# A change to a kernel

A Trainium2 kernel in raw Bass for eight cores. Each change is traced through the code before it is run; then its result is given, and at the end why.

## The inputs

From the reference program:

~~~python
kernel_name = 'mk_decoder_preln_d2_seqx_r8_a4bdd4'
~~~

The reference program's inputs, by name, type and shape, before any split over the cores:

~~~text
x: float32 [128, 64, 128]
ctx_1024: float32 [128, 64, 128]
mask_BxSxS2_ff0: float32 [128, 64, 64]
L0_attn_Wq: float32 [128, 128]
L0_attn_bq: float32 [128]
L0_attn_Wk: float32 [128, 128]
L0_attn_bk: float32 [128]
L0_attn_Wv: float32 [128, 128]
L0_attn_bv: float32 [128]
L0_attn_Wo: float32 [128, 128]
L0_attn_bo: float32 [128]
L0_attn_phase: float32 [16, 3]
L0_attn_threshold: float32 []
L0_attn_temperature: float32 []
L0_ffn_gate_w: float32 [8, 128]
L0_ffn_gate_b: float32 [8]
L0_ffn_w1: float32 [8, 256, 128]
L0_ffn_b1: float32 [8, 256]
L0_ffn_w3: float32 [8, 256, 128]
L0_ffn_b3: float32 [8, 256]
L0_ffn_w2: float32 [8, 128, 128]
L0_ffn_b2: float32 [8, 128]
L0_ffn_sw1: float32 [256, 128]
L0_ffn_sb1: float32 [256]
L0_ffn_sw3: float32 [256, 128]
L0_ffn_sb3: float32 [256]
L0_ffn_sw2: float32 [128, 128]
L0_ffn_sb2: float32 [128]
L1_attn_basis_w: float32 [64, 128]
L1_attn_core: float32 [64, 64]
L1_attn_head_residual: float32 [16, 64, 64]
L1_attn_v_w: float32 [128, 128]
L1_attn_v_b: float32 [128]
L1_attn_o_w: float32 [128, 128]
L1_attn_o_b: float32 [128]
L1_xattn_ln_g: float32 [128]
L1_xattn_ln_b: float32 [128]
L1_xattn_cln_g: float32 [128]
L1_xattn_cln_b: float32 [128]
L1_xattn_Wq: float32 [128, 1024]
L1_xattn_Wkv: float32 [128, 128]
L1_xattn_Wout: float32 [1024, 128]
L1_xattn_W1: float32 [128, 1024]
L1_xattn_W2: float32 [512, 128]
L1_ffn_w12: float32 [8, 512, 128]
L1_ffn_w3: float32 [8, 128, 256]
L1_ffn_gate_w: float32 [8, 128]
~~~

## The kernel

This version passes the check below. Parts that the changes do not touch are left out, as marked.

~~~python
import math
from contextlib import ExitStack, contextmanager
import concourse.bass as bass
from concourse import mybir
F32 = mybir.dt.float32
F32R = mybir.dt.float32r
ALU = mybir.AluOpType
ACT = mybir.ActivationFunctionType
AX = mybir.AxisListType
CORES = 8
WHOLE_BATCH, S, D = 128, 64, 128
B = WHOLE_BATCH // CORES
TOK = B * S
P = 128
TILE = 2 * S
NT = TOK // TILE
# ... lines 17 to 33 left out
def phase(nc, name):
    taken = []
    with ExitStack() as ctx:
# ... lines 37 to 39 left out
        def sems(*parts):
            return [sem(part) for part in parts]
# ... lines 42 to 47 left out
        yield sb, ps, sem, sems, open_block
# ... lines 49 to 54 left out
    def then(instruction, before=False):
# ... lines 56 to 74 left out
def layer_norm(sb, sems, name, n, twice=False):
# ... lines 76 to 78 left out
    stats_done, moments_done, inverting, shift_done, power_set, apart_dve, apart_pool = sems(*(
        f"{name}_{x}" for x in ("stats_done", "moments_done", "inverting", "shift_done", "power_set", "apart_dve", "apart_pool")))
# ... lines 81 to 84 left out
    def measure(dve, rows, i):
# ... lines 86 to 89 left out
        apart(dve, apart_dve)
# ... lines 91 to 93 left out
    def invert(pool, i):
        at = slice(i * n, (i + 1) * n)
        start, then = chain_of(pool, inverting, STEPS, apart_pool)
        start(i)
        pool.wait_ge(moments_done, i + 1)
        apart(pool, apart_pool)
# ... lines 100 to 107 left out
    def invert_first(pool):
        at = slice(0, n)
        start, then = chain_of(pool, inverting, STEPS, apart_pool)
        start(0)
        pool.wait_ge(moments_done, 1)
        apart(pool, apart_pool)
# ... lines 114 to 131 left out
def first_layer(nc, io, kept, early):
    with phase(nc, "one") as (sb, ps, sem, sems, open_block):
        HP, W = H // 2, HD + 1
        E, EX, Y, R, RING, UP_RING = 8, 9, 10, 3, 5, 6
# ... lines 136 to 142 left out
        x, q_all, vblock, scored, e, bias = kept.x, early.q_all, early.vblock, early.scored, early.e, early.bias
# ... lines 144 to 175 left out
        xnT, xnT_high, xnT_low = kept.xnT, kept.xnT_high, kept.xnT_low
        LR = S
        basis, core, core_t = (kept.latent_w[:, n:n + w] for n, w in ((0, D), (D, LR), (D + LR, LR)))
        heads = kept.latent_w[:, D + 2 * LR:].rearrange("r (h s) -> r h s", s=LR)
# ... lines 180 to 183 left out
        bank = ps("bank", [P, 8, ST])
        S_BANK, PT_BANK, O_BANK, T_BANK, Q_BANK, K_BANK = 0, 2, 4, 5, 6, 7
        Y_BANK, R_BANK = Q_BANK, K_BANK
        H_BANK, EXPERT_BANK, FRONT_BANK, C_BANK = 0, 5, 7, O_BANK
        s_ps = bank[:, S_BANK:S_BANK + 2, :].rearrange("p b t -> p (b t)")
        pt_ps = bank[:, PT_BANK:PT_BANK + 2, :].rearrange("p b t -> p (b t)")
        o_ps = bank[:, O_BANK, 0:HP * 2 * W].rearrange("p (h w) -> p h w", w=W)
        norm_set_up, norm_measure, norm_invert, norm_apply, norm_invert_first, norm_shift_first = layer_norm(sb, sems, "ln", JT)
        cross_set_up, cross_measure, cross_invert, cross_apply, *_ = layer_norm(sb, sems, "cln", 1)
        expert_set_up, expert_measure, expert_invert, expert_apply, *_ = layer_norm(sb, sems, "eln", 1)
        next_set_up, next_measure, next_invert, next_apply, *_ = layer_norm(sb, sems, "nln", JT // 2)
        x_in = [sem(f"x_in{s}") for s in range(NT // JT)]
        tpms_in, project_in, down_in, moe_in, ctx_in = sems("tpms_in", "project_in", "down_in", "moe_in", "ctx_in")
        up_in = [sem(f"up_in{g}") for g in range(EX // R)]
        step, angles_done, sines, cleared = sems("step", "angles_done", "sines", "cleared")
        warm_set, warmed, bound_ready, factors_ready, mask_done, bias_ready, xn_dve = sems(
            "warm_set", "warmed", "bound_ready", "factors_ready", "mask_done", "bias_ready", "xn_dve")
        xn_ready, t_done, xnT_ready, q_done, q_ready, k_done, k_ready, v_done, values_dve, values_act, spread_dve, spread_act, \
            spread_pool, bias_scaled = sems(
                "xn_ready", "t_done", "xnT_ready", "q_done", "q_ready", "k_done", "k_ready", "v_done", "values_dve",
                "values_act", "spread_dve", "spread_act", "spread_pool", "bias_scaled")
        s_done, added_bias, topped, shifted_ready, e_ready, pt_done, pt_ready, o_done, inverted, out_ready = sems(
            "s_done", "added_bias", "topped", "shifted_ready", "e_ready", "pt_done", "pt_ready", "o_done", "inverted", "out_ready")
        wide_ready, brow_done, brow_ready, rows_biased, squared, r_ready, r_done, rT_ready, ao_done, aoT_ready, y_done, x1_ready, \
            crossed_ready, multiplied, x2_ready = sems(
                "wide_ready", "brow_done", "brow_ready", "rows_biased", "squared", "r_ready", "r_done", "rT_ready", "ao_done",
                "aoT_ready", "y_done", "x1_ready", "crossed_ready", "multiplied", "x2_ready")
        rows_ready, front_done, front_high, front_ready, front_low, logits_done, route, exped, cw_set, cw_ready, c_done, c_ready = sems(
            "rows_ready", "front_done", "front_high", "front_ready", "front_low", "logits_done", "route", "exped", "cw_set",
            "cw_ready", "c_done", "c_ready")
        up_high_ready, up_low_ready, h_done, first_ready, product_ready, gate_clamped, linear_clamped, gated_ready, hidden_ready, expert_done, weighed_ready, added = sems(
                "up_high_ready", "up_low_ready", "h_done", "first_ready", "product_ready", "gate_clamped", "linear_clamped",
                "gated_ready", "hidden_ready", "expert_done", "weighed_ready", "added")
        next_in, latent_in, latent_step, latent_done, w_high_ready, w_low_ready, next_ready, next_done, next_high, next_rows, next_low, \
# ... lines 218 to 224 stand in the diff
        BY_VECTOR = range(2, JT)
        scale = HD ** -0.5
        BODY, LATER, ADD_LATER = 11, 3, 4
        LOGITS = (BODY, BODY + 5)
        MIX = (BODY + 4, BODY + EX + 4)
        BY_DVE, BY_ACT, BY_POOL = (range(0, 2), range(2, 3), range(0, 2), range(2, 3)), \
            (range(3, 4), range(4, 5), range(3, 4), range(4, 5)), (range(5, 6), range(6, HP), range(5, 6), range(6, HP))
        COMBINE, LATENT, NEXT, ASK = 2, BODY + 9, BODY + EX + ADD_LATER, BODY + 2 * EX
        NEXT_BANK, LATENT_STEPS = FRONT_BANK, 8
        half = lambda s: slice(s * ST, (s + 1) * ST)
        tile = lambda i: slice(i * TILE, (i + 1) * TILE)
        by_head = lambda t: t.rearrange("p (h k) -> p h k", k=S)
        wide = lambda t: t[:, :, None].broadcast_to([P, JT, E])
        late = lambda tick, fn: ((tick, JT + 1, fn), (tick + JT + 2, NT - JT - 1, lambda k: fn(JT + 1 + k)))
        def values_of(s, c):
            copy = slice(c * S, (c + 1) * S)
            products = bank[copy, PT_BANK, :].rearrange("p (t g d) -> p t g d", g=HP, d=HD)
            return vblock[copy, s * B // 2:(s + 1) * B // 2, :, c * W:c * W + HD], products
        def output_of(m):
            s, ei = divmod(m, EX)
            return s * Y + ei + (ei >= BIASED)
        def outputs_with(m):
# ... lines 247 to 257 left out
        def _(sp):
# ... lines 259 to 261 left out
            sp.dma_start(project_w[:, :], io["project_w"][:, :]).then_inc(project_in, 16)
            sp.dma_start(x[:, JT:NT, :], rows[:, JT:NT, :]).then_inc(x_in[1], 16)
            sp.dma_start(kept.latent_w[:, :], io["latent_w"][:, :]).then_inc(latent_in, 16)
            for dst, src in ((r_memory[:, :], io["ctxT"][:, :]), (decay[:, :], io["decay"][:, :])):
                sp.dma_start(dst, src).then_inc(ctx_in, 16)
            for dst, src in ((gate[:, :], io["gate0_T"][:, :]), (not_first[:, :], io["not_first"][:, :]),
                             (gate_b[:, :], io["gate0_b"].partition_broadcast(P)), (up_b[:, :, :], io["up0_b"][:, :, :]),
                             (down_b[0:EX, :], io["down0_b"][:, :])):
                sp.dma_start(dst, src).then_inc(moe_in, 16)
            for g in range(EX // R):
                if g >= UP_RING // R:
                    sp.wait_ge(up_low_ready, (g + 1) * R - UP_RING)
                at = g * R % UP_RING
                sp.dma_start(up[:, at:at + R, :, :], io["up0"][:, g * R:(g + 1) * R, :, :]).then_inc(up_in[g], 16)
            for spread in (spread_dve, spread_act, spread_pool):
                sp.wait_ge(spread, 4)
            sp.dma_start(down, io["down0"][:, :, :]).then_inc(down_in, 16)
            attention_used(sp)
            sp.dma_start(kept.weights[:, :], io["second_w"][:, :]).then_inc(next_in, 16)
        @block.gpsimd
        def _(pool):
            norm_set_up(pool)
# ... lines 284 to 289 stand in the diff
                last = pool.memset(vblock[c * S:(c + 1) * S, :, :, c * W + HD:c * W + W], 1.0)
            last.then_inc(cleared, 1)
            pool.wait_ge(cleared, 2)
            pool.memset(cw[:, :, 0:1], 1 / ALPHA).then_inc(cw_set, 1)
            norm_invert_first(pool)
            norm_invert(pool, 1)
            def spread_keys(step):
                s = step // 2
                pool.wait_ge(k_ready, s + 1)
                apart(pool, apart_pool)
                for h in BY_POOL[step]:
                    last = pool.tensor_scalar(kblock[:, h, half(s)], k_all[:, half(s)], head_mask[:, h:h + 1], 0.0, ALU.mult, ALU.add)
                last.then_inc(spread_pool, 1)
            def shift(i):
                pool.wait_ge(topped, i + 1)
                apart(pool, apart_pool)
                pool.tensor_tensor(by_head(scored[:, i % 2, :]), by_head(scored[:, i % 2, :]),
                                   top[:, i % 2, :, None].broadcast_to([P, H, S]), ALU.subtract).then_inc(shifted_ready, 1)
            def bias_rows(s):
                pool.wait_ge(brow_ready, 1)
                apart(pool, apart_pool)
                pool.wait_ge(xn_ready, s + 1)
                apart(pool, apart_pool)
                if s == 0:
                    pool.wait_ge(xn_dve, 1)
                    apart(pool, apart_pool)
                rows = x[:, s * JT:(s + 1) * JT, :]
                pool.tensor_tensor(rows, rows, brow[:, None, :].broadcast_to([P, JT, D]), ALU.add).then_inc(rows_biased, 1)
            def part_rows(i):
                pool.wait_ge(front_high, i + 1)
                apart(pool, apart_pool)
                pool.wait_ge(front_ready, i + 1)
                apart(pool, apart_pool)
                pool.tensor_tensor(xnT_low[:, tile(i)], xnT[:, tile(i)], xnT_high[:, tile(i)].bitcast(F32), ALU.subtract)\
                    .then_inc(front_low, 1)
            def add(m):
                for n in outputs_with(m):
                    pool.wait_ge(weighed_ready, n + 1)
                    apart(pool, apart_pool)
# ... lines 329 to 331 left out
            sums = kept.sums[:, :].rearrange("p (h s) -> p h s", s=LR)
            mean, by_half = kept.mean[:, :], lambda hf: heads[:, hf * HP:(hf + 1) * HP, :]
# ... lines 334 to 352 left out
            at_ticks(pool, (7 + JT - 1, 1, lambda _: part_rows(JT - 1)), (6, NT, lambda i: expert_invert(pool, i)),
                     (1, 2, lambda k: spread_keys(2 + k)), (0, NT, shift),
                     (4, NT, lambda i: cross_invert(pool, i)), *late(7, lambda i: i == JT - 1 or part_rows(i)),
                     *each((3, 6), bias_rows), (BODY + ADD_LATER, 2 * EX - LAST, add), (NEXT, 2, lambda k: next_invert(pool, k)),
# ... lines 357 to 359 left out
        def _(pe):
# ... lines 361 to 376 left out
            def project(s):
                pe.wait_ge(xnT_ready, s + 1)
                wait(pe, k_ready, s)
                pe.matmul(bank[:, K_BANK, :], wk, xnT0[:, s, :], start=True, stop=True).then_inc(k_done, 1)
                wait(pe, q_ready, s)
                pe.matmul(bank[:, Q_BANK, :], wq, xnT0[:, s, :], start=True, stop=True).then_inc(q_done, 1)
                wait(pe, values_dve, s)
                wait(pe, values_act, s)
                for b in range(B // 2):
                    for c in range(2):
                        last = pe.matmul(bank[c * S:(c + 1) * S, PT_BANK, b * S:(b + 1) * S],
                                         xnT0[:, s, b * S:(b + 1) * S], by_pair(wv)[:, :, c, :], start=True, stop=True, tile_position=(0, c * S))
                last.then_inc(v_done, 1)
            def scores(i):
                if i % JT == 0:
                    s = i // JT
                    pe.wait_ge(q_ready, s + 1)
                    for spread in (spread_dve, spread_act, spread_pool):
                        pe.wait_ge(spread, 2 * (s + 1))
                if i == 0:
                    pe.wait_ge(sines, 2)
                wait(pe, added_bias, i)
                for b in range(2):
                    at = slice(i * TILE + b * S, i * TILE + (b + 1) * S)
                    for hf in range(2):
                        rows = slice(hf * S, (hf + 1) * S)
# ... lines 403 to 408 stand in the diff
                    pe.wait_ge(values_dve, 2)
                    pe.wait_ge(values_act, 2)
                wait(pe, pt_ready, i)
                for g in range(HP):
                    last = pe.transpose(pt_ps[:, g * P:(g + 1) * P], e[:, i % 2, g * P:(g + 1) * P], ident)
                last.then_inc(pt_done, 1)
            def weigh_values(i):
                pe.wait_ge(pt_ready, i + 1)
                if i == 0:
                    pe.wait_ge(cleared, 2)
                    pe.wait_ge(brow_ready, 1)
                wait(pe, out_ready, i)
                for g in range(HP):
                    for b in range(2):
                        last = pe.matmul(bank[b * S:(b + 1) * S, O_BANK, g * 2 * W:(g + 1) * 2 * W],
                                         pt[:, i % 2, g * P + b * S:g * P + (b + 1) * S], vblock[:, 2 * i + b, g, :],
                                         start=True, stop=True, tile_position=(0, b * S))
                last.then_inc(o_done, 1)
            def bias_row(_):
                pe.wait_ge(wide_ready, 1)
                pe.matmul(bank[:, O_BANK, 0:D], bv_wide[:, :], wo, start=True, stop=True).then_inc(brow_done, 1)
            def turn_context(s):
                pe.wait_ge(r_ready, s + 1)
# ... lines 432 to 454 left out
            def gate_logits(s):
                pe.wait_ge(front_ready, (s + 1) * JT)
                pe.wait_ge(moe_in, 5 * 16)
                pe.wait_ge(out_ready, NT)
                wait(pe, c_ready, s)
                for j in range(JT):
                    t = s * JT + j
                    last = pe.matmul(bank[:, C_BANK, j * E:(j + 1) * E], xnT[:, tile(t)], gate[:, :], start=True, stop=True)
                last.then_inc(logits_done, 1)
            def turn_mix(s):
                pe.wait_ge(cw_ready, s + 1)
                for j in range(JT):
                    last = pe.transpose(bank[0:EX, C_BANK, j * P:(j + 1) * P], cw[:, s * JT + j, :], ident)
                last.then_inc(c_done, 1)
            def hidden_products(m):
                s, ei = divmod(m, EX)
                if ei == 0:
                    pe.wait_ge(front_low, (s + 1) * JT)
                if s == 0:
                    pe.wait_ge(up_low_ready, ei + 1)
                if m == 0:
                    pe.wait_ge(added_bias, NT)
                    pe.wait_ge(pt_ready, NT)
                for b in range(4):
# ... lines 479 to 484 stand in the diff
                for n in outputs_with(m):
                    s, y = expert_of(n)
                    if n == 0:
                        pe.wait_ge(aoT_ready, NT)
                        pe.wait_ge(x1_ready, NT)
                        pe.wait_ge(down_in, 16)
                    wait(pe, weighed_ready, n - 1)
                    if y == EX:
                        pe.wait_ge(c_ready, s + 1)
                    else:
                        pe.wait_ge(hidden_ready, m + 1)
                    for j in range(JT):
                        at = slice(j * P, (j + 1) * P)
                        if y == EX:
                            last = pe.matmul(bank[:, EXPERT_BANK + n % 2, at], cwT[0:EX, at], down_b[0:EX, :], start=True, stop=True)
                        else:
                            last = pe.matmul(bank[:, EXPERT_BANK + n % 2, at], hidden[:, m % R, at], down[:, y, :], start=True, stop=True)
                    last.then_inc(expert_done, 1)
            def latent_products(hf):
                pe.wait_ge(latent_step, LATENT_STEPS)
                pe.wait_ge(front_high, NT)
                pe.wait_ge(front_ready, NT)
                wait(pe, w_low_ready, hf)
                pe.matmul(bank[:, NEXT_BANK, :], basis, heads[:, hf * HP:(hf + 1) * HP, :], start=True, stop=False)
                pe.matmul(bank[:, NEXT_BANK, :], basis, core[:, None, :].broadcast_to([LR, HP, LR]), start=False, stop=True).then_inc(latent_done, 1)
            def turn_next(_):
                pe.wait_ge(next_ready, 2)
                pe.wait_ge(w_low_ready, 2)
                for j in range(JT):
                    last = pe.transpose(bank[:, NEXT_BANK, j * P:(j + 1) * P], kept.xn[:, j, :], ident)
                last.then_inc(next_done, 1)
            def ask(n):
                if n == 0:
                    pe.wait_ge(next_low, 1)
                    pe.wait_ge(first_ready, 4 * EX)
                    pe.wait_ge(product_ready, 4 * EX)
                if n >= 4:
                    pe.wait_ge((ask_act, ask_dve)[n % 2], (n - 4) // 2 + 1)
# ... lines 523 to 539 stand in the diff
            def then(instruction):
                count[0] += 1
                instruction.then_inc(step, 1)
                dve.wait_ge(step, count[0])
            row = lambda t: x[:, t, :]
            def reduce_angles():
                MAGIC = 1.5 * 2.0 ** 23
                TURN_HIGH = 6.28125
                TURN_LOW = 2 * math.pi - TURN_HIGH
                dve.wait_ge(tpms_in, 16)
                then(dve.tensor_tensor(angles[:, :, :], phases, quarters[:, :, None].broadcast_to([P, 2, HH]), ALU.add))
                then(dve.tensor_scalar(turns[:, :, :], angles[:, :, :], 1 / (2 * math.pi), MAGIC, ALU.mult, ALU.add))
                then(dve.tensor_scalar(turns[:, :, :], turns[:, :, :], MAGIC, None, ALU.subtract))
                then(dve.scalar_tensor_tensor(out=angles[:, :, :], in0=turns[:, :, :], scalar=-TURN_HIGH, in1=angles[:, :, :],
                                              op0=ALU.mult, op1=ALU.add))
                then(dve.scalar_tensor_tensor(out=angles[:, :, :], in0=turns[:, :, :], scalar=-TURN_LOW, in1=angles[:, :, :],
                                              op0=ALU.mult, op1=ALU.add))
                dve.tensor_scalar(angles[:, :, :], angles[:, :, :], math.pi, -math.pi, ALU.min, ALU.max).then_inc(angles_done, 1)
            def mask_factors():
                dve.wait_ge(sines, 1)
                then(dve.tensor_tensor(pair[:, :], angles[:, 0, :], angles[:, 1, :], ALU.mult))
                dve.tensor_tensor(factors, of_key[:, None, :].broadcast_to([P, HH, S]), pair[:, :, None].broadcast_to([P, HH, S]),
# ... lines 562 to 572 left out
            def values(s):
                dve.wait_ge(cleared, 2)
                dve.wait_ge(v_done, s + 1)
                into, products = values_of(s, 0)
                dve.tensor_copy(into, products).then_inc(values_dve, 1)
# ... lines 578 to 583 left out
            def add_bias(i):
# ... lines 585 to 588 left out
                dve.tensor_tensor(scored[:, i % 2, :], s_ps, bias[:, :], ALU.add).then_inc(added_bias, 1)
                dve.wait_ge(added_bias, i + 1)
                dve.tensor_reduce(top[:, i % 2, :], by_head(scored[:, i % 2, :]), axis=AX.X, op=ALU.max).then_inc(topped, 1)
            def normalise(i):
# ... lines 593 to 595 left out
                dve.tensor_tensor(ao[:, i, :].rearrange("p (h d) -> p h d", d=HD), o_ps[:, :, 0:HD],
                                  inv[:, i % 2, :, None].broadcast_to([P, H, HD]), ALU.mult).then_inc(out_ready, 1)
# ... lines 598 to 621 left out
            start_chain, then_route = chain_of(dve, route, ROUTE, apart_dve)
            def route_scores(s):
                start_chain(s)
                dve.wait_ge(moe_in, 5 * 16)
                logits = bank[:, C_BANK, 0:JT * E].rearrange("p (j e) -> p j e", e=E)
# ... lines 627 to 629 left out
            def route_pick(s):
# ... lines 631 to 635 left out
                then_route(dve.tensor_tensor(biased[:, :, :], score[:, :, :], gate_b[:, None, :].broadcast_to([P, JT, E]), ALU.add),
# ... lines 637 to 640 left out
            def route_mix(s):
                start_chain(s, PICKED)
                second = best[:, :, 1:2].broadcast_to([P, JT, E])
# ... lines 644 to 655 left out
            def products(m):
                ei = m % EX
                for hf in range(2):
# ... lines 659 to 661 left out
                    dve.scalar_tensor_tensor(
                        out=prod[:, m % R, hf, :], in0=bank[:, H_BANK + 2 * hf + 1, :], scalar=up_b[:, ei, 2 * hf + 1:2 * hf + 2],
# ... lines 664 to 677 left out
            def latent_low(hf):
                dve.wait_ge(w_high_ready, hf + 1)
                dve.scalar_tensor_tensor(out=latent_part(kept.w_low, hf), in0=by_latent(bank[:, NEXT_BANK, :]), scalar=LR ** -0.5,
                                         in1=latent_part(kept.w_high, hf).bitcast(F32), op0=ALU.mult, op1=ALU.subtract).then_inc(w_low_ready, 1)
# ... lines 682 to 693 left out
            def queries_next(n):
                dve.wait_ge(ask_done, n + 1)
                dve.tensor_copy(kept.qT[:, n * ST:(n + 1) * ST], bank[:, H_BANK + n % 4, :]).then_inc(ask_dve, 1)
# ... lines 697 to 713 left out
            dve.tensor_copy(bv_wide[:, :], bv.broadcast_to([P, P])).then_inc(wide_ready, 1)
            values(0)
            at_ticks(dve, (4, NT, normalise), *each(LOGITS[:1], route_scores), (BODY, 2 * EX, products), (6, NT, cross), (0, NT, add_bias),
                     (0, 1, lambda _: keys(1)), (1, 1, lambda _: values(1)),
                     (BODY - 3, 3, lambda k: [part_up(UP_RING * k // 3 + n) for n in range(UP_RING // 3)]), (4, NT, residual),
# ... lines 719 to 721 left out
                     (BODY + 3, EX - UP_RING, lambda k: part_up(UP_RING + k)), *each((LATENT, LATENT + 2), latent_low, 1),
                     (NEXT, 2, measure_next), (NEXT + 3, 1, part_next), (ASK, 1, lambda _: multiply(2 * EX - 1)), (ASK, 2, lambda k: [queries_next(HP // 2 * k + n) for n in (1, 3)]),
                     (ASK + 1, LAST, lambda k: add_last(2 * Y - LAST + k)))
        @block.scalar
        def _(act):
# ... lines 727 to 745 left out
            def values(s):
                act.wait_ge(cleared, 2)
                act.wait_ge(v_done, s + 1)
                into, products = values_of(s, 1)
                act.activation(into, products, ACT.Copy).then_inc(values_act, 1)
# ... lines 751 to 767 left out
            def evacuate_weights(i):
                act.wait_ge(pt_done, i + 1)
                wait(act, o_done, i - 1)
                act.activation(pt[:, i % 2, :], pt_ps, ACT.Copy).then_inc(pt_ready, 1)
# ... lines 772 to 793 left out
            def evacuate_mix(s):
                act.wait_ge(c_done, s + 1)
                wait(act, expert_done, (s - 1) * Y + BIASED + 1)
                act.activation(cwT[0:EX, :], bank[0:EX, C_BANK, :], ACT.Copy, scale=ALPHA).then_inc(c_ready, 1)
            def body(m):
                ei = m % EX
                act.wait_ge(moe_in, 5 * 16)
                for hf in range(2):
                    act.wait_ge(h_done, 4 * m + 2 * hf + 1)
                    wait(act, product_ready, 2 * (m - R) + hf + 1)
                    act.activation(first[:, m % R, hf, :], bank[:, H_BANK + 2 * hf, :], ACT.Identity,
# ... lines 805 to 826 left out
            def latent_high(hf):
                act.wait_ge(latent_done, hf + 1)
                act.activation(latent_part(kept.w_high, hf), by_latent(bank[:, NEXT_BANK, :]), ACT.Copy, scale=LR ** -0.5).then_inc(w_high_ready, 1)
            def normalise_next(k):
                next_apply(act, lambda t: kept.xn[:, t, :], row, k, next_ready)
# ... lines 832 to 836 left out
            def queries_next(n):
                act.wait_ge(ask_done, n + 1)
                act.activation(kept.qT[:, n * ST:(n + 1) * ST], bank[:, H_BANK + n % 4, :], ACT.Copy).then_inc(ask_act, 1)
# ... lines 840 to 854 left out
            at_ticks(act, *each(LOGITS[:1], route_exponentials), (BODY, 2 * EX, body), (ASK, 1, lambda _: gate(2 * EX - 1)),
# ... lines 856 to 858 left out
                     (3, UP_RING, part_up), (BODY + 1, EX - UP_RING, lambda k: part_up(UP_RING + k)), (5, NT, normalise_cross),
                     *late(6, normalise_front), *each(LOGITS[1:], lambda _: route_exponentials(1), 1), *each(MIX, evacuate_mix),
                     (BODY + LATER, 2 * EX, weigh), *each((LATENT, LATENT + 2), latent_high), (NEXT + 1, 2, normalise_next),
                     (NEXT + 3, 1, evacuate_next), (ASK, 2, lambda k: [queries_next(HP // 2 * k + n) for n in (0, 2)]))
def second_layer(nc, io, kept):
    with phase(nc, "two") as (sb, ps, sem, sems, open_block):
        HP, W, KV, C, E = H // 2, HD + 1, 64, 4, 8
        RING, UP_RING, UP_GROUP = 3, 4, 2
        x, xn, xnT, xnT_high, xnT_low = kept.x, kept.xn, kept.xnT, kept.xnT_high, kept.xnT_low
        ident, basis_t, wv, wo, wkv, bo, bv, gain, offset, cgain, coffset = (
            kept.weights[:, sum(SECOND_W[:n]):sum(SECOND_W[:n + 1])] for n in range(len(SECOND_W)))
        bv_wide, brow, warm = sb("bv_wide", [P, P]), sb("brow", [P, D]), sb("warm", [P, 1])
        w_high, w_low = kept.w_high, kept.w_low
        query_memory = kept.qT
# ... lines 873 to 876 left out
        with ExitStack() as latent_only:
            early = lambda part, shape: latent_only.enter_context(nc.sbuf_tensor(f"two_{part}", shape, F32))
# ... lines 879 to 887 left out
        mask, wout = kept.mask, sb("wout", [P, 2, HP, D])
# ... lines 889 to 900 left out
        bank = ps("bank", [P, 8, ST])
        two_banks = lambda at: bank[:, at:at + 2, :].rearrange("p b t -> p (b t)")
        S_BANK, PT_BANK, O_BANK, T_BANK, CONTEXT_BANK, YX_BANK, FRONT_BANK = 0, 2, 4, 5, 6, 6, 7
        FEED_BANKS, DOWN_BANK, H_BANK, EXPERT_BANK, LOGIT_BANK = (2, 4, 2, 4, 0, 0, 0, 0), (4, 0), 0, 4, (5, 6)
        s_ps, pt_ps = two_banks(S_BANK), two_banks(PT_BANK)
        o_ps = bank[:, O_BANK, 0:HP * 2 * W].rearrange("p (h w) -> p h w", w=W)
        norm_set_up, norm_measure, norm_invert, norm_apply, *_ = layer_norm(sb, sems, "ln", JT)
        cnorm_set_up, cnorm_measure, cnorm_invert, cnorm_apply, *_ = layer_norm(sb, sems, "cln", JT)
        again_set_up, again_measure, again_invert, again_apply, *_ = layer_norm(sb, sems, "xln", 1, twice=True)
        expert_set_up, expert_measure, expert_invert, expert_apply, *_ = layer_norm(sb, sems, "eln", 1)
        stored = io["stored_out"]
        causal_in, ctx_in, feed_in, wout_in, mask_in, wq_in, moe_in, down_in = sems(
            "causal_in", "ctx_in", "feed_in", "wout_in", "mask_in", "wq_in", "moe_in", "down_in")
        up_in = [sem(f"up_in{g}") for g in range(E // UP_GROUP)]
        w_parted_high, w_parted_low, cleared, warm_set, wide_ready, brow_done, brow_ready, rows_biased, \
            xn_ready, t_done, row_high, row_ready, row_low, k_done, k_ready, v_done, v_act, v_dve, q_done, q_act, q_dve = sems(
# ... lines 917 to 919 left out
        s_done, added_bias, topped, shifted_ready, e_ready, pt_done, pt_ready, o_done, inverted, out_ready, ao_done, aoT_ready, \
            y_done, x4_ready = sems(
                "s_done", "added_bias", "topped", "shifted_ready", "e_ready", "pt_done", "pt_ready", "o_done", "inverted",
                "out_ready", "ao_done", "aoT_ready", "y_done", "x4_ready")
        cn_ready, c_done, c_ready, kx_done, kx_ready, vx_done, vx_ready = sems(
            "cn_ready", "c_done", "c_ready", "kx_done", "kx_ready", "vx_done", "vx_ready")
        again_ready, front_done, front_high, front_ready, front_low, w1_high_ready, w1_low_ready, feed_done, tangents_ready, \
            gates_ready, feed_ready, down_done, x5_ready = sems(
                "again_ready", "front_done", "front_high", "front_ready", "front_low", "w1_high_ready", "w1_low_ready",
                "feed_done", "tangents_ready", "gates_ready", "feed_ready", "down_done", "x5_ready")
        sx_done, masked, topx, shiftx_ready, ex_ready, summed, invertx, share_ready, ptx_done, ptx_ready, ox_done, \
            oT_ready, yx_done, x6_ready = sems(
                "sx_done", "masked", "topx", "shiftx_ready", "ex_ready", "summed", "invertx", "share_ready", "ptx_done",
                "ptx_ready", "ox_done", "oT_ready", "yx_done", "x6_ready")
        rows_ready, last_done, last_high, last_ready, last_low, logits_done, route, exped, cw_ready, up_high_ready, \
            up_low_ready, h_done, first_ready, hidden_ready, expert_done, added = sems(
                "rows_ready", "last_done", "last_high", "last_ready", "last_low", "logits_done", "route", "exped", "cw_ready",
                "up_high_ready", "up_low_ready", "h_done", "first_ready", "hidden_ready", "expert_done", "added")
        apart_pool, apart_dve = sems("apart_pool", "apart_dve")
# ... lines 939 to 941 left out
        WIDE, BODY, LATER = 11, 22, 2
        ASK = (((2, range(0, 4)), (3, range(4, HP))), ((8, range(HP, HP + 2)), (9, range(HP + 2, HP + 4)), (10, range(HP + 4, 2 * HP))),
# ... lines 944 to 946 left out
        LOGITS = (BODY + 1, BODY + 5)
# ... lines 948 to 952 left out
        wide = lambda t: t[:, :, None].broadcast_to([P, H, S])
        both_copies = [(c, slice(c * S, (c + 1) * S)) for c in range(2)]
        rows_of_half = lambda s: x[:, s * JT:(s + 1) * JT, :]
        def values_of(s, c):
            copy = slice(c * S, (c + 1) * S)
            products = bank[copy, PT_BANK, :].rearrange("p (t g d) -> p t g d", g=HP, d=HD)
# ... lines 959 to 973 left out
        def asks(fn, chosen=slice(None), later=0):
            return [[(tick + later, 1, lambda _, steps=steps: [fn(n) for n in steps[chosen]]) for tick, steps in ticks] for ticks in ASK]
# ... lines 976 to 987 left out
        def early_used(eng):
            for used in (s_done, added_bias, o_done):
# ... lines 990 to 1015 left out
        def _(pool):
            def clear(into, value=0.0):
                count[0] += 1
                pool.memset(into, value).then_inc(cleared, 1)
                pool.wait_ge(cleared, count[0])
            count = [0]
# ... lines 1022 to 1029 left out
            def shift(i):
                pool.wait_ge(topped, i + 1)
                apart(pool, apart_pool)
                pool.tensor_tensor(by_head(scored[:, i % 2, :]), by_head(scored[:, i % 2, :]), wide(top[:, i % 2, :]),
                                   ALU.subtract).then_inc(shifted_ready, 1)
            def bias_rows(s):
                pool.wait_ge(brow_ready, 1)
                apart(pool, apart_pool)
                if s == 1:
                    pool.wait_ge(xn_ready, 1)
                    apart(pool, apart_pool)
                pool.tensor_tensor(rows_of_half(s), rows_of_half(s), brow[:, None, :].broadcast_to([P, JT, D]), ALU.add)\
                    .then_inc(rows_biased, 1)
            def part_front(i, high, ready, low):
                pool.wait_ge(high, i + 1)
                apart(pool, apart_pool)
                pool.wait_ge(ready, i + 1)
                apart(pool, apart_pool)
                pool.tensor_tensor(xnT_low[:, tile(i)], xnT[:, tile(i)], xnT_high[:, tile(i)].bitcast(F32), ALU.subtract).then_inc(low, 1)
            part_last = lambda i: part_front(i, last_high, last_ready, last_low)
            def shift_wide(i):
                pool.wait_ge(topx, i + 1)
                apart(pool, apart_pool)
                pool.tensor_tensor(by_head(scored[:, i % 2, :]), by_head(scored[:, i % 2, :]), wide(top[:, i % 2, :]),
                                   ALU.subtract).then_inc(shiftx_ready, 1)
            def share(i):
                pool.wait_ge(invertx, i + 1)
                apart(pool, apart_pool)
# ... lines 1058 to 1065 left out
        def _(pe):
# ... lines 1067 to 1077 left out
            def project_values(s):
# ... lines 1079 to 1081 left out
                for b in range(B // 2):
                    at = slice(s * ST + b * S, s * ST + (b + 1) * S)
                    for c, copy in both_copies:
                        last = pe.matmul(bank[copy, PT_BANK, b * S:(b + 1) * S], xnT[:, at], by_pair(wv)[:, :, c, :],
                                         start=True, stop=True, tile_position=(0, c * S))
                last.then_inc(v_done, 1)
            def ask(n):
                if n < HP:
                    pe.wait_ge(row_low, 1)
                else:
                    pe.wait_ge(front_low, (JT // 2, JT)[n % HP // 4] if n < 2 * HP else NT)
                if n == HP:
                    pe.wait_ge(w_parted_low, 1)
                    pe.wait_ge(added_bias, NT)
                if n == HP + 4:
                    pe.wait_ge(pt_ready, NT)
                if n == 2 * HP:
                    pe.wait_ge(vx_ready, 2)
                    pe.wait_ge(front_high, NT)
                    pe.wait_ge(front_ready, NT)
                before = [k for k in range(n // HP * HP, n) if ASK_BANKS[k] == ASK_BANKS[n]]
                if before:
                    pe.wait_ge((q_act, q_dve)[before[-1] % 2], before[-1] // 2 + 1)
                for g, at, columns in query_of(n)[3]:
                    last = product_of_parts(pe, bank[:, ASK_BANKS[n], columns], (w_high[:, g, :], w_low[:, g, :]),
                                            (xnT_high[:, at], xnT_low[:, at]))
                last.then_inc(q_done, 1)
            def scores(i):
# ... lines 1110 to 1112 left out
                wait(pe, added_bias, i)
                quarters(pe, i, keys_all).then_inc(s_done, 1)
            def turn_weights(i):
# ... lines 1116 to 1119 left out
                wait(pe, pt_ready, i)
# ... lines 1121 to 1123 left out
            def weigh_values(i):
                pe.wait_ge(pt_ready, i + 1)
# ... lines 1126 to 1155 left out
            def context_keys(s):
                pe.wait_ge(c_ready, s + 1)
# ... lines 1158 to 1214 left out
            def weigh_wide(i):
# ... lines 1216 to 1221 left out
                for b, tokens in both_copies:
                    for c, rows in both_copies:
                        into = (c + b) % 2 * S
                        last = pe.matmul(bank[into:into + S, O_BANK + b, :], context_v[rows, 2 * i + b, :], ptx[rows, i % 2, :, tokens],
                                         start=True, stop=True, tile_position=(c * S, into))
# ... lines 1227 to 1252 left out
            def hidden_products(m):
# ... lines 1254 to 1261 left out
                for b in range(4):
# ... lines 1263 to 1265 left out
                    product_of_parts(pe, bank[:, H_BANK + b, :], (up_high[:, ei, b, :], up_low[:, ei, b, :]),
# ... lines 1267 to 1283 left out
            at_ticks(pe, (0, NT, scores), (WIDE, NT, scores_wide), (1, 1, lambda _: project_keys(1)),
                     (1, 1, lambda _: project_values(1)), (0, 1, turn_rows), *asks(ask)[0], (2, 1, bias_row),
                     (WIDE + 3, NT, turn_wide), (WIDE + 4, NT, weigh_wide), (BODY, 2 * E, hidden_products),
# ... lines 1287 to 1289 left out
                     *each(CONTEXT, context_values, 2), *asks(ask)[1], *feeds(feed_forward, (0, 1, 2, 4, 6)),
                     (WIDE + 5, NT, project_wide), *each(DOWN, feed_down), *asks(ask)[2], *feeds(feed_forward, (3, 5, 7)),
                     *each(LOGITS, gate_logits), (BODY + LATER, 2 * E, outputs))
        @block.vector
        def _(dve):
# ... lines 1295 to 1303 left out
            def values(s):
                dve.wait_ge(v_done, s + 1)
                into, products = values_of(s, 0)
                dve.tensor_copy(into, products).then_inc(v_dve, 1)
            def queries(n):
# ... lines 1309 to 1311 left out
                into, products, scale, _ = query_of(n)
                dve.tensor_scalar(into, products, scale, None, ALU.mult).then_inc(q_dve, 1)
            def add_bias(i):
# ... lines 1315 to 1318 left out
                dve.tensor_tensor(scored[:, i % 2, :], s_ps, causal[:, :], ALU.add).then_inc(added_bias, 1)
                dve.wait_ge(added_bias, i + 1)
                dve.tensor_reduce(top[:, i % 2, :], by_head(scored[:, i % 2, :]), axis=AX.X, op=ALU.max).then_inc(topped, 1)
            def normalise(i):
# ... lines 1323 to 1325 left out
                dve.tensor_tensor(ao[:, i, :].rearrange("p (h d) -> p h d", d=HD), o_ps[:, :, 0:HD],
                                  inv[:, i % 2, :, None].broadcast_to([P, H, HD]), ALU.mult).then_inc(out_ready, 1)
# ... lines 1328 to 1362 left out
            def mask_scores(i):
# ... lines 1364 to 1368 left out
                dve.tensor_tensor(by_head(scored[:, i % 2, :]), by_head(s_ps), mask[:, i, None, :].broadcast_to([P, H, S]), ALU.add)\
# ... lines 1370 to 1393 left out
            start_chain, then_route = chain_of(dve, route, ROUTE, apart_dve)
            def route_scores(s):
# ... lines 1396 to 1404 left out
                then_route(dve.scalar_tensor_tensor(out=shifted[:, :, :], in0=biased[:, :, :], scalar=2.0,
                                                    in1=both[:, :, :].broadcast_to([P, JT, E]), op0=ALU.mult, op1=ALU.subtract))
            def route_pick(s):
                start_chain(s, EXP_INPUT)
                second = best[:, :, 1:2].broadcast_to([P, JT, E])
# ... lines 1410 to 1414 left out
                then_route(dve.tensor_tensor(rank[:, :, :], rank[:, :, :], above_n[:, :, None].broadcast_to([P, JT, E]), ALU.add))
# ... lines 1416 to 1422 left out
            def products(m):
                for hf in range(2):
# ... lines 1425 to 1427 left out
                    dve.tensor_tensor(hidden[:, m % RING, hf, :], bank[:, H_BANK + 2 * hf + 1, :], first[:, m % RING, hf, :], ALU.mult)\
# ... lines 1429 to 1443 left out
            dve.tensor_copy(bv_wide[:, :], bv.broadcast_to([P, P])).then_inc(wide_ready, 1)
            at_ticks(dve, (4, NT - 1, normalise), *asks(queries, BY_DVE, 1)[1][:2], (WIDE + 6, NT, residual_wide), (WIDE + 2, NT, sums),
# ... lines 1446 to 1448 left out
                     *asks(queries, BY_DVE)[2], *feeds(feed_forward), (BODY, 2 * E, products),
                     (DOWN[0], 1, lambda _: add_feed(0)), (9, 1, part_w1), *each(LOGITS, route_scores),
                     *each(LOGITS, route_pick, 2), (BODY + LATER + 1, 2 * E, add), (BODY - 3, E, part_up))
        @block.scalar
        def _(act):
# ... lines 1454 to 1474 left out
            def values(s):
                act.wait_ge(v_done, s + 1)
                into, products = values_of(s, 1)
                act.activation(into, products, ACT.Copy).then_inc(v_act, 1)
            def queries(n):
# ... lines 1480 to 1482 left out
                into, products, scale, _ = query_of(n)
                act.activation(into, products, ACT.Copy, scale=scale).then_inc(q_act, 1)
# ... lines 1485 to 1488 left out
            def evacuate_weights(i):
                act.wait_ge(pt_done, i + 1)
                wait(act, o_done, i - 1)
                act.activation(pt[:, i % 2, :], pt_ps, ACT.Copy).then_inc(pt_ready, 1)
# ... lines 1493 to 1495 left out
            def evacuate_context(s):
                act.wait_ge(c_done, s + 1)
                act.activation(cnT[:, half(s)], bank[:, CONTEXT_BANK, :], ACT.Identity, bias=coffset, scale=cgain).then_inc(c_ready, 1)
# ... lines 1499 to 1554 left out
            def body(m):
                for hf in range(2):
# ... lines 1557 to 1560 left out
                    act.activation(first[:, m % RING, hf, :], bank[:, H_BANK + 2 * hf, :], ACT.Silu).then_inc(first_ready, 1)
            act.wait_ge(warm_set, 1)
            act.activation(warm[:, :], warm[:, :], ACT.Exp)
            keys(0)
            normalise()
            at_ticks(act, (BODY, 2 * E, body), (BODY, 1, lambda _: normalise_last(JT)), *each(CONTEXT, evacuate_context, 1),
                     *each(CONTEXT, context_keys, 2), *each(CONTEXT, context_values, 3), (1, 1, lambda _: keys(1)),
                     (0, 2, values), (0, 1, evacuate_rows), (WIDE + 1, NT, exponentials_wide), *asks(queries, BY_ACT)[0],
                     (4, NT, evacuate_outputs), (2, NT, evacuate_weights), (1, NT, exponentials), (WIDE + 3, NT, evacuate_wide),
                     (6, NT, front), (WIDE + 7, NT, last_front), *asks(queries, BY_ACT)[2], *feeds(tangents),
                     (4, 1, part_weights), (6, 1, part_w1), (WIDE + 4, NT, outputs_wide), (5, NT, normalise_again),
                     (WIDE + 6, JT, normalise_last), (WIDE + 7 + JT, JT - 1, lambda k: normalise_last(JT + 1 + k)),
                     *each(LOGITS, route_exponentials, 1), (BODY - 3, E, part_up), *asks(queries, BY_ACT)[1])
SECOND_W = (P, S, D, D, 2 * S, D, 1, 1, 1, 1, 1)
class Buffers:
    pass
def build(nc, io):
    io["stored_out"] = [nc.alloc_semaphore(name=f"out_stored{u}") for u in range(2)]
    with ExitStack() as whole:
        def keep(part, shape, dtype=F32):
            return whole.enter_context(nc.sbuf_tensor(f"kept_{part}", shape, dtype))
        kept, early = Buffers(), Buffers()
# ... lines 1583 to 1588 stand in the diff
            early.q_all, early.vblock = take("q_all", [P, TOK]), take("vblock", [P, B, H // 2, 2 * (HD + 1)])
            early.scored, early.e, early.bias = take("scored", [P, 2, HK]), take("e", [P, 2, HK]), take("bias", [P, HK])
            early.pt_memory, early.angle_memory = take("pt_memory", [P, 2 * HK]), take("angle_memory", [P, 2 * TOK])
        kept.qT, kept.xn = keep("qT", [P, 2 * H // 2 * ST]), keep("xn", [P, NT, D])
        kept.w_high, kept.w_low = (keep(n, [P, H // 2, P], F32R) for n in ("w_high", "w_low"))
        kept.weights = keep("weights", [P, sum(SECOND_W)])
        kept.mask, _ = keep("mask", [P, NT, S]), keep("rest_of_attention", [P, S])
        first_layer(nc, io, kept, early)
        second_layer(nc, io, kept)
def constants():
    import numpy as np
    f = np.float32
    token = np.arange(TILE) % S
    turn = np.arange(S) / S * (2.0 * math.pi)
    sin, cos, sin_half, cos_half = np.sin(turn), np.cos(turn), np.sin(turn / 2), np.cos(turn / 2)
    waves = [(sin, cos, "c0", "c1"), (-sin, sin, "c0", "s1"), (cos, cos, "s0", "c1"), (-cos, sin, "s0", "s1")]
    for of_key, name in ((sin, "c1"), (cos, "s1")):
        waves += [(cos_half, of_key * cos_half, name, "c2"), (-sin_half, of_key * sin_half, name, "c2"),
                  (-sin_half, of_key * cos_half, name, "s2"), (-cos_half, of_key * sin_half, name, "s2")]
    for of_query, name in ((cos, "c0"), (-sin, "s0")):
        waves += [(sin_half * of_query, cos_half, name, "c2"), (cos_half * of_query, sin_half, name, "c2"),
                  (cos_half * of_query, cos_half, name, "s2"), (-sin_half * of_query, sin_half, name, "s2")]
    term = np.zeros((S, 2 * S), f)
    term[:len(waves)] = [np.concatenate([of_query, of_key]) for of_query, of_key, *_ in waves]
    which = np.full((S, 2), -1)
    which[:len(waves)] = [[int(n[1]) for n in names] for *_, names in ((w[0], w[1], w[2:]) for w in waves)]
    quarter = np.zeros((S, 2), f)
    quarter[:len(waves)] = [[math.pi / 2 if n[0] == "c" else 0.0 for n in w[2:]] for w in waves]
    head = np.arange(P)[:, None] // HD % (H // 2) == np.arange(H // 2)[None, :]
    seen = token[:, None] >= np.arange(S)[None, :]
    decay = np.where(np.arange(ST) % S == 0, 0.0, 0.9).astype(f)
    first_expert = np.where(np.arange(JT * 8) % 8 == 0, 0.0, 1.0).astype(f)
    return {
# ... lines 1622 to 1626 left out
        "decay": np.broadcast_to(decay, (P, ST)),
        "not_first": np.broadcast_to(first_expert, (P, JT * 8)),
# ... lines 1629 to 1632 left out
def layouts(x):
# ... lines 1634 to 1640 left out
    return {
        **{n: c[n] for n in ("causal", "decay", "not_first")},
        "project_w": np.concatenate([c["ident"], g("L0_attn_Wq"), g("L0_attn_Wk"), g("L0_attn_Wv"), g("L0_attn_Wo"),
                                     col(g("L0_attn_bq")), col(g("L0_attn_bk")), col(g("L0_attn_bv")), c["head_mask"],
                                     np.broadcast_to(g("L0_attn_bo"), (P, D)),
                                     *(np.broadcast_to(g(n).reshape(1, 1), (P, 1)) for n in ("L0_attn_threshold", "L0_attn_temperature"))], 1),
# ... lines 1647 to 1653 left out
        "second_w": np.concatenate([c["ident"], g("L1_attn_basis_w").T, g("L1_attn_v_w").T, g("L1_attn_o_w").T, g("L1_xattn_Wkv"),
                                    np.broadcast_to(g("L1_attn_o_b"), (P, D)),
# ... lines 1656 to 1688 left out
~~~

## The check

Each version is built for the chip and then run in the instruction-level simulator with its race detector on. The run must end, and the outputs must be finite and agree with the reference within bounds. A version can fail by a data race, a semaphore race, a deadlock, NaN or inf, wrong values, a read of memory that it has not written, or a refusal by the build. The simulator fills memory that was never written with NaN and refuses most reads of bytes that still belong to an earlier tile.

## Change 1, to the kernel above

~~~diff
--- before.py
+++ after.py
@@ -218,7 +218,7 @@
             ask_done, ask_act, ask_dve = sems(
                 "next_in", "latent_in", "latent_step", "latent_done", "w_high_ready", "w_low_ready", "next_ready", "next_done", "next_high",
                 "next_rows", "next_low", "ask_done", "ask_act", "ask_dve")
-        apart_pool, apart_dve = sems("apart_pool", "apart_dve")
+        apart_pool, apart_dve, idle_set = sems("apart_pool", "apart_dve", "idle_set")
         block = open_block()
         BIASED, LAST = 7, 2
         ROUTE, EXP_INPUT, PICKED = 12, 2, 7
@@ -284,6 +284,7 @@
             cross_set_up(pool)
             expert_set_up(pool)
             next_set_up(pool)
+            pool.memset(kept.idle[:, :].bitcast(F32), 1.0).then_inc(idle_set, 1)
             pool.memset(vblock[:, :, :, :], 0.0).then_inc(cleared, 1)
             pool.wait_ge(cleared, 1)
             for c in range(2):
@@ -403,6 +404,15 @@
                         last = pe.matmul(s_ps[b * S:(b + 1) * S, hf * ST:(hf + 1) * ST], q_all[rows, at],
                                          kblock[rows, :, at], start=True, stop=True, tile_position=(hf * S, b * S))
                 last.then_inc(s_done, 1)
+            def stay_busy(into, count):
+                for _ in range(count):
+                    pe.matmul(bank[:, into, :], kept.idle[:, :], kept.idle[:, None, :].broadcast_to([P, 4, P]), start=True, stop=True)
+            def busy_before_turn(i):
+                pe.wait_ge(pt_ready, i)
+                stay_busy(PT_BANK, 3 if i < 5 else 4)
+            def busy_after_scores(_):
+                pe.wait_ge(added_bias, NT)
+                stay_busy(S_BANK, 4)
             def turn_weights(i):
                 pe.wait_ge(e_ready, i + 1)
                 if i == 0:
@@ -479,6 +489,8 @@
                     if b % 2 == 0:
                         wait(pe, first_ready, 2 * m + b // 2 - 1)
                         wait(pe, product_ready, 2 * m + b // 2 - 1)
+                    if m < 4 and b == 2:
+                        stay_busy(H_BANK + b, 3)
                     product_of_parts(pe, bank[:, H_BANK + b, :], (up_high[:, ei, b, :], up_low[:, ei, b, :]),
                                      (xnT_high[:, half(s)], xnT_low[:, half(s)])).then_inc(h_done, 1)
             def outputs(m):
@@ -523,17 +535,21 @@
                 product_of_parts(pe, bank[:, H_BANK + n % 4, :], (kept.w_high[:, n, :], kept.w_low[:, n, :]),
                                  (xnT_high[:, half(0)], xnT_low[:, half(0)])).then_inc(ask_done, 1)
             mask_sums()
+            pe.wait_ge(idle_set, 1)
             pe.wait_ge(project_in, 16)
             turn_rows(0)
             project(0)
             turn_rows(1)
             at_ticks(pe, (0, NT, scores), (0, 1, lambda _: project(1)), (0, 1, bias_row), *each(LOGITS[:1], gate_logits),
                      (BODY, 2 * EX, hidden_products),
+                     (3, NT - 1, lambda k: busy_before_turn(k + 1)),
                      (4, JT, turn_outputs), (2, NT, turn_weights), (4 + JT, JT, lambda k: turn_outputs(JT + k)),
                      (4, NT, project_outputs), (3, NT, weigh_values), *late(7, turn_front), (2, 2, turn_context),
                      *each(LOGITS[1:], lambda _: gate_logits(1)), *each(MIX, turn_mix), *each((LATENT, LATENT + 2), latent_products),
                      (NEXT + 3, 1, turn_next), (BODY + LATER, 2 * EX, outputs),
-                     (ASK, 2, lambda k: [ask(HP // 2 * k + n) for n in range(HP // 2)]))
+                     (ASK, 2, lambda k: [ask(HP // 2 * k + n) for n in range(HP // 2)]), (NT, BODY - NT, busy_after_scores))
+            pe.wait_ge(c_ready, 2)
+            stay_busy(C_BANK, 8)
         @block.vector
         def _(dve):
             count = [0]
@@ -1583,6 +1599,7 @@
         kept.x, kept.xnT = keep("x", [P, NT, D]), keep("xnT", [P, TOK])
         kept.xnT_high, kept.xnT_low = (keep(n, [P, TOK], F32R) for n in ("xnT_high", "xnT_low"))
         kept.latent_w, kept.mean, kept.sums = (keep(n, [S, w]) for n, w in (("latent_w", D + 2 * S + H * S), ("mean", S), ("sums", H * S // 2)))
+        kept.idle = keep("idle", [P, P], F32R)
         with ExitStack() as attention:
             def take(part, shape):
                 return attention.enter_context(nc.sbuf_tensor(f"early_{part}", shape, F32))
~~~

### Trace

1. The diff, in order.
 - Hunk 1 adds semaphore `idle_set`.
 - Hunk 2 adds a GpSimd memset of `kept.idle` (viewed as F32) to 1.0, which increments `idle_set`.
 - Hunk 3 adds `stay_busy(into, count)`, plus `busy_before_turn` (bank 2) and `busy_after_scores` (bank 0).
 - Hunk 4 adds three filler matmuls into bank 2 inside `hidden_products` for m < 4, b == 2.
 - Hunk 5 adds a wait on `idle_set`, the tick entries `(3, NT - 1, ...)` and `(NT, BODY - NT, ...)`, and a tail of 8 fillers into `C_BANK` = 4 behind `c_ready` ≥ 2.
 - Hunk 6 adds `kept.idle`, [128, 128] F32R, 512 bytes per partition.

2. Constants. B = 16, TOK = 1024, TILE = 128, NT = 8. `s_ps` spans two banks (1024 columns), and each half holds HP heads of 64 keys, so HP = 8, H = 16, HK = 1024. JT = 4 follows from the 512-column banks and `JT * P`. EX = 9, BODY = 11.

3. Who writes `kept.idle` before the first read? `pool.memset(kept.idle[:, :].bitcast(F32), 1.0).then_inc(idle_set, 1)` covers all 128 x 128 elements. PE executes `pe.wait_ge(idle_set, 1)` before `turn_rows(0)`, and every filler comes later. The semaphore has one increment and one wait of 1. GpSimd reaches the memset after four set-ups and waits for nothing of PE in the printed lines there. `mask_sums()` stands before the wait and uses no idle data.

4. Do `idle`'s bytes overlap anything? It is entered on `whole` before the attention stack. The early tensors take 4096 + 9216 + 8192 + 8192 + 4096 + 8192 + 8192 = 50176 bytes. The kept ones that replace them take 32768 + 4096 + 8192 + 2836 + 2048 + 256 = 50196. Both stacks start after `idle`, so both shift by 512 and the overlay between them is unchanged. The phase-one tensors are partly left out, so the space total cannot be formed; the growth is half a KiB.

5. Operand legality. The stationary operand is [128, 128]; the moving one is `kept.idle[:, None, :].broadcast_to([P, 4, P])`, 512 columns. The output `bank[:, into, :]` is 512 fp32, exactly one bank. `latent_products` already gives a broadcast 3-D moving operand against a flat bank. One open point is dtype: idle is written as F32 and read as F32R, whereas the printed producers of parted operands write F32R directly. The Trainium skill does not say whether the builder demands a rounded producer for float32r. The value 1.0 loses nothing under rounding. This stays a residual risk for a refusal.

6. `busy_before_turn(k + 1)`, ticks 3 to 9. At tick 3, i = 1: `pe.wait_ge(pt_ready, 1)`, then 3 matmuls into bank 2. Bank 2 held the transposes of tile 0 from tick 2, read by `act.activation(pt[:, i % 2, :], pt_ps, ACT.Copy).then_inc(pt_ready, 1)`. The count 1 means that read is complete. The next writer is `turn_weights(1)` later in the same tick. At tick 6, i = 4: `pt_ready` ≥ 4, tile 3 evacuated. At tick 9, i = 7: `pt_ready` ≥ 7, four matmuls, then `turn_weights(7)`. Could the fillers land between a transpose and its read? Transposes of tile i come after the filler in the list, and no filler follows until `pt_ready` ≥ i + 1.

7. Bank 2 also held value products. `turn_weights(0)` at tick 2 waits `values_dve` and `values_act` ≥ 2, before any filler. No VectorE read of bank 2 is therefore open.

8. Does the earlier wait create a cycle? `pt_ready` ≥ i needs `evacuate_weights(i - 1)`, which needs `pt_done` ≥ i (turned at tick i + 1) and `o_done` ≥ i - 1 (`weigh_values(i - 2)`, also tick i + 1). The filler is at tick i + 2, so PE's share is already issued. The wait now precedes `turn_outputs` of the same tick, where formerly the first to have it was `turn_weights`. ScalarE's tick for the evacuation is in the left-out lines. A cycle would need ScalarE to wait for that tick's output turn before evacuating an earlier tile; nothing printed shows that.

9. `busy_after_scores`, ticks 8, 9 and 10: `added_bias` ≥ 8, then bank 0. `scores(7)` is issued at tick 7, and `dve.tensor_tensor(scored[...], s_ps, bias...)` increments `added_bias` once its read ends. At 8 all eight tiles are read. The following `tensor_reduce` reads `scored` in SBUF. The next bank 0 user is `hidden_products(0)` at tick 11, on PE itself. DVE's tick 7 entries before `add_bias(7)` include `normalise(3)`, needing `weigh_values(3)` of PE tick 6, and `cross(1)`. The printed entries need nothing from PE tick 8 onward.

10. Fillers in `hidden_products`. At b = 2 the waits give `first_ready` ≥ 2m and `product_ready` ≥ 2m. Bank 2 is read by `first` with hf = 1, whose increment for m - 1 is number 2(m - 1) + 2 = 2m. For m = 0, `pt_ready` ≥ NT stands before the loop. For m = 3 the wait is 6, after both halves of m = 2. The filler follows the wait and precedes the product.

11. Could ScalarE read bank 2 while fillers write? It waits `h_done` ≥ 4m + 3, given by the b = 2 product after the fillers. The tensor engine page of the Trainium skill states that MATMULs start and complete in program order, so that increment implies the fillers are finished. Fillers carry no `then_inc`, so `h_done` counts keep their meaning.

12. Accumulation bits. Each filler has `start=True`, which clears bits across bank and quadrants, as the PSUM page of the Trainium skill says. No group is open in banks 0, 2 or 4 at those points. The body of `product_of_parts` is left out. If its first matmul starts its group, as each new sum over the previous m's values already requires, the value 128 left there is overwritten.

13. The tail. `c_ready` ≥ 2 means both `evacuate_mix` reads of bank 4 are complete. `route_scores` read the logits there before `cw_ready`, and `o_ps` readers ended by `out_ready` ≥ NT, which `gate_logits` waits for. Expert banks are 5 and 6, the next-layer bank 7, the ask banks 0 to 3. Layer two's first bank 4 data comes from later PE instructions, so PE order covers it.

14. The semaphore total in phase one, from printed names, is near 130 plus a few, against the 256 on the core, of which some are reserved.

15. Weighing. No race, cycle or value change follows from the printed lines. The riskiest new access is the bank 2 filler before each turn, closed by `pe.wait_ge(pt_ready, i)` against `evacuate_weights(i - 1)`. The remaining doubts are the F32-to-F32R producer and unseen tick placements. The forecast is a pass.

Verdict before the run: it passes the check (chance of passing: 84 in 100).

### Result

The version passed the check. It also gave the right result on a Trainium2 chip.

## Why change 1 passed

A near version read memory that it had not written, or went out of bounds:

~~~text
RuntimeError: Attempt to read data for sbuf tensor kept_idle (id: 25) accessed memory that's potentially conflicting with
  - early_angle_memory (line 1604, 
~~~

From that version to this one:

~~~diff
--- before.py
+++ after.py
@@ -1600,4 +1600,5 @@
         kept.xnT_high, kept.xnT_low = (keep(n, [P, TOK], F32R) for n in ("xnT_high", "xnT_low"))
         kept.latent_w, kept.mean, kept.sums = (keep(n, [S, w]) for n, w in (("latent_w", D + 2 * S + H * S), ("mean", S), ("sums", H * S // 2)))
+        kept.idle = keep("idle", [P, P], F32R)
         with ExitStack() as attention:
             def take(part, shape):
@@ -1609,5 +1610,4 @@
         kept.w_high, kept.w_low = (keep(n, [P, H // 2, P], F32R) for n in ("w_high", "w_low"))
         kept.weights = keep("weights", [P, sum(SECOND_W)])
-        kept.idle = keep("idle", [P, P], F32R)
         kept.mask, _ = keep("mask", [P, NT, S]), keep("rest_of_attention", [P, S])
         first_layer(nc, io, kept, early)
~~~

`kept.idle` is written once, by `pool.memset(kept.idle[:, :].bitcast(F32), 1.0)`, and then read by every filler until the tail of the first layer. Its bytes must therefore belong to nothing else for that whole time. `kept.idle = keep("idle", [P, P], F32R)` stands before `with ExitStack() as attention:`, so the early tensors are placed behind it.

The near version took it after `kept.weights`, on space the closed attention stack had given back. Counted from the stack's start, without padding, `early_angle_memory` covers bytes 41984 to 50176. The kept tensors up to `weights` end at 47892, which puts idle at 47892 to 48404, inside it. The message names exactly that pair: a read of `kept_idle` conflicting with `early_angle_memory`. The reader was likely a filler matmul, since the message printed gives no instruction. The rule is stated under The check: the simulator refuses most reads of bytes that still belong to an earlier tile.

In PSUM, fillers enter bank 2 only behind `pe.wait_ge(pt_ready, i)`, or in `hidden_products` behind `pe.wait_ge(pt_ready, NT)` for m = 0 and the `first_ready` wait for m = 1 to 3. They enter bank 0 behind `pe.wait_ge(added_bias, NT)`, and bank 4 behind `pe.wait_ge(c_ready, 2)`. A later `h_done` also covers the uncounted fillers, because the Trainium skill's tensor engine page says matmuls complete in program order.

The trace in hindsight. The forecast was right. Step 4 decided it: idle is taken before the attention stack, so it lies outside the overlay. Its sums, 50176 and 50196, recount correctly. Step 15 ranked the bank 2 filler as riskiest, while the near run shows the placement was the tighter point.

Step 8 has a false count: "`o_done` ≥ i - 1 (`weigh_values(i - 2)`, also tick i + 1)". `evacuate_weights(i - 1)` calls `wait(act, o_done, i - 2)`, met by `weigh_values(i - 3)` at tick i. The conclusion stands, with more slack.

The pass settles the F32-to-F32R doubt of step 5 for this build and, in the simulator, the unseen tick placements of steps 8 and 9. Step 12 rested on the left-out body of `product_of_parts`, step 8 on ScalarE's left-out tick entries.

To carry over. When a change adds a long-lived SBUF buffer beside stacks whose space is reused, add up byte offsets to see whether its place overlaps tensors still used while it is read. Filler matmuls also need a wait for the last reader of the bank they overwrite.
